# A change to a kernel

A Trainium2 kernel in raw Bass. Each change is traced through the code before it is run; then its result is given, and at the end why.

## The inputs

The reference program's inputs, by name, type and shape:

~~~text
L0_attn_x: float32 [16, 512, 128]
L0_attn_wave_w: float32 [16, 128]
L0_attn_wave_b: float32 [16]
L0_attn_kernel_w: float32 [512, 128]
L0_attn_kernel_b: float32 [512]
L0_attn_out_w: float32 [128, 128]
L0_ffn_w12: float32 [8, 512, 128]
L0_ffn_w3: float32 [8, 128, 256]
L0_ffn_gate_w: float32 [8, 128]
L0_c: float32 [16, 128]
L0_wmod: float32 [128, 768]
~~~

## The kernel

This version passes the check below.

~~~python
import concourse.bass as bass
from concourse import mybir
from contextlib import ExitStack
B, L, C = 16, 512, 128
HEADS, D, TAPS, BINS = 8, 16, 32, 64
P = 128
RES = 8
HP = 64
PAIRS = B // 2
NX = L + RES
NG = NX // 8
KROW = BINS + 4
KALL = HEADS * KROW
KHALF = KALL // 2
NV = NX + 2
DO = D + 1
NJ = L // P
TILES = RES * HEADS
UNIT = 2 ** 19
RING = 3
EXPERTS, FF = 8, 256
HALVES = FF // P
NTOK = 512
RPT = NTOK // P
EPS = 1e-5
MAX_FREQ, MIN_FREQ = 16.0, 1.0
def build(nc, x, wave_wT, wave_b, kern_wT, kern_b, out_wT, w12T, w3T, gateT, cT, wmod,
          c_rel, c_bin, c_tok, c_ident, c_iota, out):
    fp32, i32, u32 = mybir.dt.float32, mybir.dt.int32, mybir.dt.uint32
    ALU, ACT, AX = mybir.AluOpType, mybir.ActivationFunctionType, mybir.AxisListType
    def rows(ap, extra):
        return bass.AP(ap.tensor, ap.offset, [list(ap.ap[0])] + [list(e) for e in extra])
    xflat = x.rearrange("b l c -> (b l c)").rearrange("(i p n) -> p i n", i=PAIRS, p=P)
    oflat = out.rearrange("b l c -> (b l c)").rearrange("(i p n) -> i p n", i=PAIRS, p=P)
    modscr = nc.dram_tensor("mod_scratch", [B, 6 * C], fp32, kind="Internal")
    hscr = nc.dram_tensor("h_scratch", [PAIRS, 2 * L * C], fp32, kind="Internal")
    kscr = nc.dram_tensor("k_scratch", [PAIRS, RES, P * KALL], fp32, kind="Internal")
    ctx = ExitStack()
    with ctx:
        def sb(name, shape, dt=fp32):
            return ctx.enter_context(nc.sbuf_tensor(name, shape, dt))
        def pb(name):
            return ctx.enter_context(nc.psum_tensor(name, [P, 512], fp32))
        def sem(name):
            return ctx.enter_context(nc.semaphore(name))
        rel = sb("rel", [P, NV])
        binpos = sb("binpos", [P, BINS - 1])
        tokpos = sb("tokpos", [P, RES])
        ident = sb("ident", [P, P])
        iota = sb("iota", [P, EXPERTS])
        kw = sb("kw", [P, KALL])
        kbias = sb("kbias", [P, KALL])
        ww = sb("ww", [P, 2 * HEADS])
        wbias = sb("wbias", [P, 2 * HEADS])
        ow = sb("ow", [P, C])
        w12 = sb("w12", [P, EXPERTS * 2 * FF])
        w3 = sb("w3", [P, EXPERTS * HALVES, C])
        gw = sb("gw", [P, EXPERTS])
        ct = sb("ct", [P, B])
        cs = sb("cs", [P, B])
        mod = sb("mod", [B, 6 * C])
        msign = sb("msign", [B, C])
        mabs = sb("mabs", [B, C])
        xs = sb("xs", [P, PAIRS, RES * C])
        xc = sb("xc", [P, RES, C])
        mb = sb("mb", [P, 6, C])
        stats = sb("stats", [P, RES, 6])
        mv = sb("mv", [P, 2, RES, 2])
        var = sb("var", [P, RES])
        std = sb("std", [P, RES])
        rstd = sb("rstd", [P, 2, RES])
        mb1 = sb("mb1", [P, 2, C])
        rtmp = sb("rtmp", [P, RES])
        hn = sb("hn", [P, RES, C])
        ht = sb("ht", [P, RES, P])
        h2t = sb("h2t", [P, RES, P])
        xo = sb("xo", [P, RES, C])
        gb = sb("gb", [P, C])
        hjr = sb("hjr", [P, 2 * NJ, C])
        hj = sb("hj", [P, 2 * NJ, HEADS * DO])
        hedge = sb("hedge", [P, 2, C])
        wv = sb("wv", [P, RES, 2 * HEADS])
        freq = sb("freq", [P, RES, HEADS])
        shift = sb("shift", [P, RES, HEADS])
        inv = sb("inv", [P, RES, HEADS])
        pscale = sb("pscale", [P, RES, HEADS])
        pbias = sb("pbias", [P, RES, HEADS])
        dcap = sb("dcap", [P, RES, HEADS])
        ufloor = sb("ufloor", [P, RES, HEADS])
        posf = sb("posf", [P, RES, HEADS])
        left = sb("left", [P, RES, HEADS])
        wtot = sb("wtot", [P, RES, HEADS])
        kn = sb("kn", [P, RES, HEADS, KROW])
        kdiff = sb("kdiff", [P, 2, HEADS, BINS - 1])
        vq = sb("vq", [P, HEADS, BINS - 1])
        vq2 = sb("vq2", [P, 2, HEADS, BINS - 1])
        tq = sb("tq", [P, HEADS, BINS - 1], i32)
        tq2 = sb("tq2", [P, HEADS, BINS - 1], i32)
        tk = sb("tk", [P, HEADS, BINS - 1])
        red = sb("red", [P, HEADS])
        ks = sb("ks", [P, 2, KALL])
        vt = sb("vt", [P, 2, NV])
        xt = sb("xt", [P, 2, NV], i32)
        frac = sb("frac", [P, 2, 2, NV], i32)
        up = sb("up", [P, 2, NX])
        down = sb("down", [P, 2, NX])
        aup = sb("aup", [P, RING, NX])
        adown = sb("adown", [P, RING, NX])
        att = sb("att", [P, 2, 512])
        ys = sb("ys", [P, HEADS, DO])
        clip = sb("clip", [P, HEADS])
        clipl = sb("clipl", [P, HEADS])
        clipr = sb("clipr", [P, HEADS])
        ya = sb("ya", [P, C])
        yb = sb("yb", [P, C])
        yy = sb("yy", [P, RES, C])
        sc = sb("sc", [P, RES, EXPERTS])
        top = sb("top", [P, RES, 8])
        topi = sb("topi", [P, RES, 8], u32)
        topf = sb("topf", [P, RES, 8])
        gd = sb("gd", [P, RES])
        ge = sb("ge", [P, RES])
        g1 = sb("g1", [P, RES])
        g2 = sb("g2", [P, RES])
        gden = sb("gden", [P, RES])
        oh1 = sb("oh1", [P, RES, EXPERTS])
        oh2 = sb("oh2", [P, RES, EXPERTS])
        prob = sb("prob", [P, RES, EXPERTS])
        sh = sb("sh", [P, 2, NTOK])
        hid = sb("hid", [P, 2, HALVES, NTOK])
        acc = sb("acc", [P, RES, C])
        wm = acc[:, 0:6, :].rearrange("p a c -> p (a c)")
        cell = sb("cell", [P, 1])
        pcell = sb("pcell", [P, 1])
        ps = [pb(f"ps{n}") for n in range(8)]
        ps_t, ps_k, ps_y, ps_e, ps_f = ps[0:2], ps[2:4], ps[2], ps[3], [ps[4:6], ps[6:8]]
        s_const, s_mod, s_modst, s_modld = sem("consts_loaded"), sem("mod_done"), sem("mod_stored"), sem("mod_loaded")
        s_silu, s_modps = sem("silu_done"), sem("mod_product")
        s_setup = sem("ones_set")
        s_xc, s_var, s_std, s_h = sem("x_copied"), sem("variance"), sem("deviation"), sem("h_ready")
        s_hst, s_hld, s_hj = sem("h_stored"), sem("h_loaded"), sem("hj_ready")
        s_tp, s_tc = sem("transposed"), sem("transposed_copied")
        s_wps, s_wv, s_tanh, s_par = sem("wave_product"), sem("wave_biased"), sem("tanh_done"), sem("params_ready")
        s_kps, s_kn, s_kst = sem("k_product"), sem("k_ready"), [sem(f"k_stored{n}") for n in range(RES)]
        s_vq, s_kdf, s_w = sem("bin_v_ready"), sem("bin_steps_ready"), sem("tap_counts_read")
        s_ksl = [sem(f"ks_loaded{n}") for n in range(2)]
        s_v, s_cl, s_d, s_up, s_down = sem("v_ready"), sem("v_clamped"), sem("fractions_ready"), sem("up_ready"), sem("down_ready")
        s_aup, s_adown = sem("up_weighted"), sem("down_weighted")
        s_at, s_atc, s_y = sem("a_transposed"), sem("a_copied"), sem("y_product")
        s_yu, s_yy = sem("y_read"), sem("y_ready")
        s_op, s_gp, s_gc, s_gd, s_ge = sem("out_product"), sem("gate_product"), sem("gate_used"), sem("gap_ready"), sem("gap_exp")
        s_f, s_si, s_hid, s_e, s_ac = sem("ff_product"), sem("silu_ready"), sem("hidden_ready"), sem("expert_product"), sem("expert_added")
        s_o, s_out, s_ch = sem("out_ready"), sem("out_stored"), sem("dve_step")
        s_end, s_fin = sem("pass_done"), sem("experts_gated")
        s_m1, s_xr = sem("first_modulation_loaded"), sem("x_in_output")
        AHEAD = 3
        LAST = TILES + 5
        consts = [(rel[:], c_rel), (binpos[:], c_bin), (tokpos[:], c_tok), (ident[:], c_ident), (iota[:], c_iota),
                  (kw[:], kern_wT), (ww[:], wave_wT), (ow[:], out_wT), (gw[:], gateT),
                  (ct[:], cT), (wm, wmod), (w12[:], w12T), (w3[:], w3T.rearrange("k p c -> p k c"))]
        for dst, src, n in ((kbias, kern_b, KALL), (wbias, wave_b, 2 * HEADS)):
            consts.append((dst[:], bass.AP(src.tensor, src.offset, [[0, P], [1, n]])))
        NCONST = 16 * (len(consts) + PAIRS)
        NLN = RES + 1
        block = ctx.enter_context(nc.Block())
        @block.sync
        def _(sp):
            for dst, src in consts:
                sp.dma_start(dst, src).then_inc(s_const, 16)
            for i in range(PAIRS):
                sp.dma_start(xs[:, i, :], xflat[:, i, :]).then_inc(s_const, 16)
            sp.wait_ge(s_mod, 2)
            sp.dma_start(modscr[:, :], mod[:, :]).then_inc(s_modst, 16)
            sp.wait_ge(s_modst, 16)
            def snap(v):
                return v if isinstance(v, int) else sp.snap(v)
            def pinned(ap):
                return bass.AP(ap.tensor, snap(ap.offset), [list(e) for e in ap.ap])
            def first_modulation(i):
                return [pinned(bass.AP(a.tensor, a.offset, [[0, HP], [1, 2 * C]])) for a in (modscr[bass.ds(2 * i + b, 1), :] for b in range(2))]
            def load_first(src):
                for b in range(2):
                    sp.dma_start(mb1[HP * b:HP * b + HP, :, :].rearrange("p a c -> p (a c)"), src[b]).then_inc(s_m1, 16)
            load_first(first_modulation(0))
            def pair(i, more):
                row = [modscr[bass.ds(2 * i + b, 1), :] for b in range(2)]
                row = [pinned(bass.AP(a.tensor, a.offset, [[0, HP], [1, 6 * C]])) for a in row]
                after = first_modulation(i + 1) if more else None
                hall = hscr[bass.ds(i, 1), :]
                hst = pinned(hall.rearrange("o (p n) -> (o p) n", p=P))
                hin = pinned(hall.rearrange("o (q j c) -> (o j) q c", q=2 * NJ, j=P))
                edges = [(b, e, pinned(bass.AP(hall.tensor, hall.offset + (b * L + tok) * C, [[0, HP], [1, C]])))
                         for b in range(2) for e, tok in ((0, 0), (1, L - 1))]
                n_h, n_hst, n_end = snap(i + 1), snap(16 * i + 16), snap(2 * i + 2)
                sp.wait_ge(s_h, n_h)
                sp.dma_start(hst, yy[:, :, :].rearrange("p r c -> p (r c)")).then_inc(s_hst, 16)
                sp.wait_ge(s_hst, n_hst)
                sp.dma_start(hjr[:, :, :], hin).then_inc(s_hld, 16)
                for b, e, src in edges:
                    sp.dma_start(hedge[HP * b:HP * b + HP, e, :], src).then_inc(s_hld, 16)
                sp.wait_ge(s_end, n_end)
                for b in range(2):
                    sp.dma_start(mb[HP * b:HP * b + HP, :, :].rearrange("p a c -> p (a c)"), row[b]).then_inc(s_modld, 16)
                if more:
                    load_first(after)
                n_kst = snap(16 * i + 16)
                def bins_out(r):
                    dst = pinned(kscr[bass.ds(i, 1), r, :].rearrange("o (p n) -> (o p) n", p=P))
                    n_kn = snap(2 * (RES * i + r + 1))
                    sp.wait_ge(s_kn, n_kn)
                    sp.dma_start(dst, kn[:, r, :, :].rearrange("p h k -> p (h k)")).then_inc(s_kst[r], 16)
                def bins_in(r):
                    kr = kscr[bass.ds(i, 1), r, :]
                    src = [pinned(bass.AP(kr.tensor, kr.offset + b * HP * KALL + BINS // 2 + 1, [[KALL - 1, HP], [1, KALL]])) for b in range(2)]
                    if r == 0:
                        sp.wait_ge(s_kst[0], n_kst)
                    if r == 1:
                        for stored in s_kst[1:]:
                            sp.wait_ge(stored, n_kst)
                    if r >= 2:
                        sp.wait_ge(s_adown, snap(TILES * i + HEADS * (r - 1)))
                    for b in range(2):
                        sp.dma_start(ks[HP * b:HP * b + HP, r % 2, :], src[b]).then_inc(s_ksl[r % 2], 16)
                for r in range(RES):
                    bins_out(r)
                    if r == 2:
                        bins_in(0)
                for r in range(1, RES):
                    bins_in(r)
                if not (isinstance(i, int) and i == 0):
                    store(i - 1)
            def store(f):
                dst = pinned(oflat[bass.ds(f, 1), :, :].rearrange("o p n -> (o p) n"))
                sp.wait_ge(s_o, snap(f + 1))
                sp.dma_start(dst, xo[:, :, :].rearrange("p r c -> p (r c)")).then_inc(s_out, 16)
            pair(0, True)
            with sp.Fori(1, PAIRS - 1) as i:
                pair(i, True)
            pair(PAIRS - 1, False)
            store(PAIRS - 1)
            sp.wait_ge(s_out, 16 * PAIRS)
        @block.gpsimd
        def _(pool):
            c_one = ident[:, 0:1]
            pool.wait_ge(s_const, NCONST)
            for q in range(2 * NJ):
                pool.memset(rows(hj[:, q, D:D + 1], [[DO, HEADS]]), 1.0).then_inc(s_setup, 1)
            pool.wait_ge(s_setup, 2 * NJ)
            def pair(i):
                pool.wait_ge(s_end, 2 * i + 2)
                pool.wait_ge(s_hld, 80 * (i + 1))
                pool.tensor_tensor(pcell[:, :], c_one, c_one, ALU.mult)
                for q in range(2 * NJ):
                    pool.tensor_copy(hj[:, q, :].rearrange("p (h d) -> p h d", d=DO)[:, :, 0:D],
                                     hjr[:, q, :].rearrange("p (h d) -> p h d", d=D)).then_inc(s_hj, 1)
                pool.wait_ge(s_par, i + 1)
                for r in range(RES):
                    if r >= 2:
                        pool.wait_ge(s_w, RES * i + r - 1)
                    if r >= 1:
                        pool.wait_ge(s_vq, 2 * (RES * i + r))
                    pool.tensor_tensor(vq[:, :, :], rows(binpos[:, :], [[0, HEADS], [1, BINS - 1]]),
                                       rows(pscale[:, r, :], [[1, HEADS], [0, BINS - 1]]), ALU.mult).then_inc(s_vq, 1)
                    pool.wait_ge(s_vq, 2 * (RES * i + r) + 1)
                    pool.tensor_tensor(vq2[:, r % 2, :, :], vq[:, :, :],
                                       rows(pbias[:, r, :], [[1, HEADS], [0, BINS - 1]]), ALU.add).then_inc(s_vq, 1)
                    pool.wait_ge(s_kn, 2 * (RES * i + r + 1))
                    pool.tensor_tensor(kdiff[:, r % 2, :, :], kn[:, r, :, 3:2 + BINS],
                                       kn[:, r, :, 2:1 + BINS], ALU.subtract).then_inc(s_kdf, 1)
            pair(0)
            with pool.Fori(1, PAIRS) as i:
                pair(i)
        @block.scalar
        def _(act):
            act.wait_ge(s_const, NCONST)
            act.activation(cs[:, :], ct[:, :], ACT.Silu).then_inc(s_silu, 1)
            act.wait_ge(s_modps, 2)
            for n in range(2):
                act.activation(mod[:, n * 384:n * 384 + 384], ps[n][0:B, 0:384], ACT.Copy).then_inc(s_silu, 1)
            def gated(f, t):
                u = (t - 2) // 2
                if t % 2 == 0 and 0 <= u < 2 * EXPERTS * HALVES:
                    act.wait_ge(s_f, 64 * f + 2 * u + 1)
                    if u >= 2:
                        act.wait_ge(s_hid, 32 * f + u - 1)
                    act.activation(sh[:, u % 2, :], ps_f[u % 2][0][:, :], ACT.Silu).then_inc(s_si, 1)
            def fetched(i):
                act.activation(xc[:, :, :].rearrange("p r c -> p (r c)"), xs[:, bass.ds(i, 1), :].rearrange("p o n -> p (o n)"),
                               ACT.Copy).then_inc(s_xc, 1)
            fetched(0)
            act.wait_ge(s_var, 1)
            act.activation(std[:, :], var[:, :], ACT.Sqrt).then_inc(s_std, 1)
            def pair(i, experts, more):
                for n in range(2):
                    act.wait_ge(s_tp, 6 * i + n + 1)
                    act.activation(ht[:, 4 * n:4 * n + 4, :].rearrange("p r t -> p (r t)"), ps_t[n][:, :], ACT.Copy).then_inc(s_tc, 1)
                act.wait_ge(s_end, 2 * i + 2)
                act.wait_ge(s_wv, i + 1)
                act.activation(freq[:, :, :], rows(wv[:, 0, 0:1], [[2, TILES]]), ACT.Tanh, scale=0.5).then_inc(s_tanh, 1)
                act.activation(shift[:, :, :], rows(wv[:, 0, 1:2], [[2, TILES]]), ACT.Tanh).then_inc(s_tanh, 1)
                act.wait_ge(s_par, i + 1)
                def scaled(t):
                    r, h = t // HEADS, t % HEADS
                    if t >= 2:
                        act.wait_ge(s_cl, 2 * (TILES * i + t - 1))
                    act.activation(vt[:, t % 2, :], rel[:, :], ACT.Identity, bias=pbias[:, r, h:h + 1],
                                   scale=pscale[:, r, h:h + 1]).then_inc(s_v, 1)
                def copied(t):
                    act.wait_ge(s_at, TILES * i + t + 1)
                    if t >= 2:
                        act.wait_ge(s_y, TILES * i + t - 1)
                    act.activation(att[:, t % 2, :], ps_t[t % 2][:, :], ACT.Copy).then_inc(s_atc, 1)
                scaled(0)
                scaled(1)
                for t in range(TILES):
                    r, h = t // HEADS, t % HEADS
                    act.wait_ge(s_d, TILES * i + t + 1)
                    if t >= 2:
                        act.wait_ge(s_aup, TILES * i + t - 1)
                    act.activation(up[:, t % 2, :], frac[:, t % 2, 0, 0:NX], ACT.Relu, bias=ufloor[:, r, h:h + 1]).then_inc(s_up, 1)
                    if t >= 2:
                        act.wait_ge(s_adown, TILES * i + t - 1)
                    act.activation(down[:, t % 2, :], frac[:, t % 2, 1, 1:NX + 1], ACT.Relu, bias=dcap[:, r, h:h + 1], scale=-1.0).then_inc(s_down, 1)
                    if t + 2 < TILES:
                        scaled(t + 2)
                    if t >= 2:
                        copied(t - 2)
                    if experts:
                        gated(i - 1, t)
                copied(TILES - 2)
                copied(TILES - 1)
                if experts:
                    for t in range(TILES, LAST):
                        gated(i - 1, t)
                if more:
                    fetched(i + 1)
                for n in range(2):
                    act.wait_ge(s_tp, 6 * i + 2 + n + 1)
                    act.activation(ht[:, 4 * n:4 * n + 4, :].rearrange("p r t -> p (r t)"), ps_t[n][:, :], ACT.Copy).then_inc(s_tc, 1)
                if more:
                    act.wait_ge(s_var, 2 * i + 2)
                    act.activation(std[:, :], var[:, :], ACT.Sqrt).then_inc(s_std, 1)
                if experts:
                    act.wait_ge(s_out, 16 * i)
                act.activation(xo[:, :, :].rearrange("p r c -> p (r c)"), xs[:, bass.ds(i, 1), :].rearrange("p o n -> p (o n)"),
                               ACT.Copy).then_inc(s_xr, 1)
                act.wait_ge(s_var, 2 * i + (3 if more else 2))
                act.activation(std[:, :], var[:, :], ACT.Sqrt).then_inc(s_std, 1)
                for n in range(2):
                    act.wait_ge(s_tp, 6 * i + 4 + n + 1)
                    act.activation(h2t[:, 4 * n:4 * n + 4, :].rearrange("p r t -> p (r t)"), ps_t[n][:, :], ACT.Copy).then_inc(s_tc, 1)
                act.wait_ge(s_gd, i + 1)
                act.activation(ge[:, :], gd[:, :], ACT.Exp).then_inc(s_ge, 1)
            pair(0, False, True)
            with act.Fori(1, PAIRS - 1) as i:
                pair(i, True, True)
            pair(PAIRS - 1, True, False)
            for t in range(LAST):
                gated(PAIRS - 1, t)
        @block.tensor
        def _(pe):
            pe.wait_ge(s_silu, 1)
            for n in range(2):
                nc.tensor.matmul(ps[n][0:B, 0:384], cs[:, :], wm[:, n * 384:n * 384 + 384], start=True, stop=True).then_inc(s_modps, 1)
            pe.wait_ge(s_silu, 3)
            def pair(i, experts):
                def turned(src, n):
                    for r in range(4):
                        last = nc.tensor.transpose(ps_t[n][:, r * P:r * P + P], src[:, 4 * n + r, :], ident[:, :])
                    last.then_inc(s_tp, 1)
                pe.wait_ge(s_h, i + 1)
                if experts:
                    pe.wait_ge(s_gd, i)
                for n in range(2):
                    turned(yy, n)
                pe.wait_ge(s_tc, 6 * i + 2)
                for r in range(RES):
                    last = nc.tensor.matmul(ps_f[1][1][:, r * 16:r * 16 + 16], ht[:, r, :], ww[:, :], start=True, stop=True)
                last.then_inc(s_wps, 1)
                for c in range(2 * RES):
                    cols = slice(KHALF * (c % 2), KHALF * (c % 2) + KHALF)
                    if c >= 2:
                        pe.wait_ge(s_kn, 2 * RES * i + c - 1)
                    nc.tensor.matmul(ps_k[c % 2][:, 0:KHALF], ht[:, c // 2, :], kw[:, cols], start=True, stop=True).then_inc(s_kps, 1)
                pe.wait_ge(s_kn, 2 * RES * (i + 1))
                pe.wait_ge(s_hj, 2 * NJ * (i + 1))
                def weigh(t):
                    r, h = t // HEADS, t % HEADS
                    pe.wait_ge(s_atc, TILES * i + t + 1)
                    if h == 0 and r >= 1:
                        pe.wait_ge(s_yu, RES * i + r)
                    for b in range(2):
                        for j in range(NJ):
                            last = nc.tensor.matmul(ps_y[HP * b:HP * b + HP, h * DO:h * DO + DO],
                                                    att[:, t % 2, j * P + HP * b:j * P + HP * b + HP],
                                                    hj[:, b * NJ + j, h * DO:h * DO + DO], start=(j == 0), stop=(j == NJ - 1))
                    last.then_inc(s_y, 1)
                for t in range(TILES):
                    r = t // HEADS
                    pe.wait_ge(s_aup, TILES * i + t + 1)
                    pe.wait_ge(s_adown, TILES * i + t + 1)
                    if t >= 2:
                        pe.wait_ge(s_atc, TILES * i + t - 1)
                    for j in range(NJ):
                        o = RES - r + j * P
                        dst = ps_t[t % 2][:, j * P:j * P + P]
                        nc.tensor.matmul(dst, aup[:, t % RING, o:o + P], ident[:, :], is_transpose=True, start=True, stop=False)
                        last = nc.tensor.matmul(dst, adown[:, t % RING, o - 1:o - 1 + P], ident[:, :], is_transpose=True, start=False, stop=True)
                    last.then_inc(s_at, 1)
                    if t >= 2:
                        weigh(t - 2)
                    if experts:
                        experts_step(i - 1, t)
                weigh(TILES - 2)
                weigh(TILES - 1)
                if experts:
                    for t in range(TILES, LAST):
                        experts_step(i - 1, t)
                pe.wait_ge(s_yy, RES * (i + 1))
                for n in range(2):
                    turned(yy, n)
                pe.wait_ge(s_tc, 6 * i + 4)
                for r in range(RES):
                    last = nc.tensor.matmul(ps_k[r // 4][:, (r % 4) * C:(r % 4) * C + C], ht[:, r, :], ow[:, :], start=True, stop=True)
                last.then_inc(s_op, 1)
                pe.wait_ge(s_gc, i + 1)
                for n in range(2):
                    turned(hn, n)
                pe.wait_ge(s_tc, 6 * i + 6)
                for r in range(RES):
                    last = nc.tensor.matmul(ps_t[0][:, r * 8:r * 8 + 8], h2t[:, r, :], gw[:, :], start=True, stop=True)
                last.then_inc(s_gp, 1)
            def experts_step(f, t):
                u, part, v, g = t // 2, t % 2, (t - 6) // 4, (t - 6) % 4
                if u < 2 * EXPERTS * HALVES:
                    q, e, k = u // 16, u // 2 % EXPERTS, u % 2
                    if u >= 2 and part == 0:
                        pe.wait_ge(s_hid, 32 * f + u - 1)
                    o = e * 2 * FF + part * FF + k * P
                    nc.tensor.matmul(ps_f[u % 2][part][:, :], w12[:, o:o + P],
                                     h2t[:, RPT * q:RPT * q + RPT, :].rearrange("p r t -> p (r t)"), start=True, stop=True).then_inc(s_f, 1)
                if g < 2 and 0 <= v < 2 * EXPERTS:
                    e = v % EXPERTS
                    if g == 0:
                        pe.wait_ge(s_hid, 32 * f + 2 * v + 2)
                        if v >= 1:
                            pe.wait_ge(s_ac, 64 * f + RPT * v)
                    for m in (2 * g, 2 * g + 1):
                        for k in range(HALVES):
                            last = nc.tensor.matmul(ps_e[:, m * C:m * C + C], hid[:, v % 2, k, m * P:m * P + P],
                                                    w3[:, e * HALVES + k, :], start=(k == 0), stop=(k == HALVES - 1))
                    if g == 1:
                        last.then_inc(s_e, 1)
            pair(0, False)
            with pe.Fori(1, PAIRS) as i:
                pair(i, True)
            for t in range(LAST):
                experts_step(PAIRS - 1, t)
        CHAIN = chain_len()
        @block.vector
        def _(dve):
            n = [0]
            base = [0]
            def link(ins):
                n[0] += 1
                ins.then_inc(s_ch, 1)
                dve.wait_ge(s_ch, base[0] + n[0])
            def fence():
                nc.vector.memset(cell[:, :], 0.0)
            dve.wait_ge(s_silu, 3)
            for a in (1, 4):
                link(nc.vector.tensor_scalar(mod[:, a * C:a * C + C], mod[:, a * C:a * C + C], 1.0, None, ALU.add))
            for a in (2, 5):
                g = mod[:, a * C:a * C + C]
                nc.vector.tensor_scalar(msign[:, :], g, 0.0, 2.0, ALU.is_ge, ALU.mult)
                link(nc.vector.scalar_tensor_tensor(mabs[:, :], g, -1.0, g, ALU.mult, ALU.max))
                link(nc.vector.tensor_scalar(mabs[:, :], mabs[:, :], 0.25, None, ALU.max))
                link(nc.vector.tensor_scalar(msign[:, :], msign[:, :], -1.0, None, ALU.add))
                nc.vector.tensor_tensor(g, msign[:, :], mabs[:, :], ALU.mult).then_inc(s_mod, 1)
                dve.wait_ge(s_mod, 1 if a == 2 else 2)
            setup = n[0]
            nc.vector.memset(cell[:, :], 0.0).then_inc(s_end, 2)
            def experts_step(f, t):
                u, v = (t - 3) // 2, (t - 8) // 4
                if t % 2 == 1 and 0 <= u < 2 * EXPERTS * HALVES:
                    dve.wait_ge(s_si, 32 * f + u + 1)
                    dve.wait_ge(s_f, 64 * f + 2 * u + 2)
                    if u >= 4:
                        dve.wait_ge(s_e, 16 * f + u // 2 - 1)
                    nc.vector.tensor_tensor(hid[:, u // 2 % 2, u % 2, :], sh[:, u % 2, :], ps_f[u % 2][1][:, :], ALU.mult).then_inc(s_hid, 1)
                if t % 4 == 0 and 0 <= v < 2 * EXPERTS:
                    q, e = v // EXPERTS, v % EXPERTS
                    dve.wait_ge(s_e, 16 * f + v + 1)
                    if e:
                        dve.wait_ge(s_ac, 64 * f + RPT * v)
                    for m in range(RPT):
                        r = q * RPT + m
                        o = ps_e[:, m * C:m * C + C]
                        if e == 0:
                            nc.vector.tensor_scalar(acc[:, r, :], o, prob[:, r, 0:1], None, ALU.mult).then_inc(s_ac, 1)
                        else:
                            nc.vector.scalar_tensor_tensor(acc[:, r, :], o, prob[:, r, e:e + 1], acc[:, r, :], ALU.mult, ALU.add).then_inc(s_ac, 1)
            def finished(f):
                dve.wait_ge(s_ac, 64 * f + 64)
                nc.vector.tensor_tensor(acc[:, :, :], acc[:, :, :], rows(gb[:, :], [[0, RES], [1, C]]), ALU.mult).then_inc(s_fin, 1)
                dve.wait_ge(s_fin, f + 1)
                nc.vector.tensor_tensor(xo[:, :, :], xo[:, :, :], acc[:, :, :], ALU.add).then_inc(s_o, 1)
            def deviations(which, k, src):
                for r in range(RES):
                    ins = nc.vector.bn_stats(stats[:, r, :], src[:, r, :])
                link(ins)
                fence()
                for r in range(RES):
                    ins = nc.vector.bn_aggr(mv[:, which, r, :], stats[:, r, :])
                link(ins)
                nc.vector.tensor_scalar(var[:, :], rows(mv[:, which, 0, 1:2], [[2, RES]]), EPS, None, ALU.add).then_inc(s_var, 1)
                dve.wait_ge(s_std, k)
                y = rstd[:, which, :]
                link(nc.vector.reciprocal(y, std[:, :]))
                link(nc.vector.tensor_tensor(rtmp[:, :], y, y, ALU.mult))
                link(nc.vector.tensor_tensor(rtmp[:, :], rtmp[:, :], var[:, :], ALU.mult))
                link(nc.vector.tensor_scalar(rtmp[:, :], rtmp[:, :], -0.5, 1.5, ALU.mult, ALU.add))
                link(nc.vector.tensor_tensor(y, y, rtmp[:, :], ALU.mult))
            def normed(which, src, dst, scale, bias, done):
                for r in range(RES):
                    ins = nc.vector.tensor_scalar(dst[:, r, :], src[:, r, :], mv[:, which, r, 0:1], rstd[:, which, r:r + 1], ALU.subtract, ALU.mult)
                link(ins)
                link(nc.vector.tensor_tensor(dst[:, :, :], dst[:, :, :], rows(scale, [[0, RES], [1, C]]), ALU.mult))
                nc.vector.tensor_tensor(dst[:, :, :], dst[:, :, :], rows(bias, [[0, RES], [1, C]]), ALU.add).then_inc(done, 1)
            dve.wait_ge(s_xc, 1)
            deviations(0, 1, xc)
            dve.wait_ge(s_m1, 32)
            normed(0, xc, yy, mb1[:, 1, :], mb1[:, 0, :], s_h)
            setup = n[0]
            def pair(i, experts, more):
                n[0] = 0
                base[0] = CHAIN * i + setup
                T0 = TILES * i
                dve.wait_ge(s_wps, i + 1)
                nc.vector.tensor_tensor(wv[:, :, :], ps_f[1][1][:, 0:RES * 16].rearrange("p (r w) -> p r w", w=16),
                                        rows(wbias[:, :], [[0, RES], [1, 2 * HEADS]]), ALU.add).then_inc(s_wv, 1)
                dve.wait_ge(s_tanh, 2 * (i + 1))
                half = (MAX_FREQ - MIN_FREQ) / 2
                link(nc.vector.tensor_scalar(freq[:, :, :], freq[:, :, :], half, MIN_FREQ + half, ALU.mult, ALU.add))
                link(nc.vector.reciprocal(inv[:, :, :], freq[:, :, :]))
                nc.vector.tensor_tensor(left[:, :, :], freq[:, :, :], shift[:, :, :], ALU.mult)
                link(nc.vector.tensor_scalar(pscale[:, :, :], inv[:, :, :], float(UNIT), None, ALU.mult))
                nc.vector.tensor_scalar(pbias[:, :, :], shift[:, :, :], -float(UNIT), 15.5 * UNIT - 1, ALU.mult, ALU.add)
                nc.vector.tensor_scalar(dcap[:, :, :], pscale[:, :, :], -1.0, None, ALU.add)
                link(nc.vector.tensor_scalar(posf[:, :, :], freq[:, :, :], 1.0 / UNIT, None, ALU.mult))
                nc.vector.tensor_scalar(ufloor[:, :, :], pscale[:, :, :], -float(UNIT - 1), 0.0, ALU.add, ALU.min)
                link(nc.vector.tensor_tensor(left[:, :, :], left[:, :, :], rows(tokpos[:, :], [[1, RES], [0, HEADS]]), ALU.add))
                nc.vector.tensor_scalar(left[:, :, :], left[:, :, :], L / 2.0, None, ALU.is_lt).then_inc(s_par, 1)
                def total(r):
                    dve.wait_ge(s_vq, 2 * (RES * i + r + 1))
                    link(nc.vector.tensor_scalar(tq[:, :, :], vq2[:, r % 2, :, :], -1.0, float(TAPS * UNIT - 1), ALU.max, ALU.min))
                    link(nc.vector.tensor_scalar(tq2[:, :, :], tq[:, :, :], 19, None, ALU.arith_shift_right))
                    dve.wait_ge(s_kdf, RES * i + r + 1)
                    link(nc.vector.scalar_tensor_tensor(tk[:, :, :], tq2[:, :, :], 1.0, kdiff[:, r % 2, :, :], ALU.add, ALU.mult))
                    link(nc.vector.reduce_sum(red[:, :], tk[:, :, :], AX.X))
                    nc.vector.scalar_tensor_tensor(wtot[:, r, :], rows(kn[:, r, 0, 1 + BINS:2 + BINS], [[KROW, HEADS]]), float(TAPS), red[:, :],
                                                   ALU.mult, ALU.subtract).then_inc(s_w, 1)
                def clamped(t):
                    dve.wait_ge(s_v, T0 + t + 1)
                    if t >= 1:
                        dve.wait_ge(s_d, T0 + t)
                    nc.vector.tensor_scalar(xt[:, 0, :], vt[:, t % 2, :], -float(UNIT), float((TAPS - 1) * UNIT), ALU.max, ALU.min).then_inc(s_cl, 1)
                    nc.vector.tensor_scalar(xt[:, 1, :], vt[:, t % 2, :], -1.0, float(TAPS * UNIT - 1), ALU.max, ALU.min).then_inc(s_cl, 1)
                def fractions(t):
                    dve.wait_ge(s_cl, 2 * (T0 + t + 1))
                    if t >= 2:
                        dve.wait_ge(s_up, T0 + t - 1)
                        dve.wait_ge(s_down, T0 + t - 1)
                    nc.vector.tensor_scalar(frac[:, t % 2, :, :], xt[:, :, :], UNIT - 1, None, ALU.bitwise_and).then_inc(s_d, 1)
                def weighted(t, part, out_, ready, done):
                    r, h = t // HEADS, t % HEADS
                    dve.wait_ge(ready, T0 + t + 1)
                    if t >= RING:
                        dve.wait_ge(s_at, T0 + t - RING + 1)
                    ins = nc.vector.tensor_tensor(out_[:, t % RING, :].rearrange("p (g k) -> p g k", k=8), part[:, t % 2, :].rearrange("p (g k) -> p g k", k=8),
                                                  rows(ks[:, r % 2, h * KROW:h * KROW + 1], [[1, NG], [0, 8]]), ALU.mult)
                    ins.then_inc(done, 1)
                def combined(r):
                    dve.wait_ge(s_y, T0 + HEADS * (r + 1))
                    if r == 0:
                        dve.wait_ge(s_hld, 80 * (i + 1))
                    dve.wait_ge(s_w, RES * i + r + 1)
                    nc.vector.tensor_tensor(ys[:, :, :], ps_y[:, 0:HEADS * DO].rearrange("p (h d) -> p h d", d=DO),
                                            rows(posf[:, r, :], [[1, HEADS], [0, DO]]), ALU.mult).then_inc(s_yu, 1)
                    dve.wait_ge(s_yu, RES * i + r + 1)
                    link(nc.vector.tensor_tensor(clip[:, :], wtot[:, r, :], rows(ys[:, 0, D:D + 1], [[DO, HEADS]]), ALU.subtract))
                    link(nc.vector.tensor_tensor(clipl[:, :], clip[:, :], left[:, r, :], ALU.mult))
                    link(nc.vector.tensor_tensor(clipr[:, :], clip[:, :], clipl[:, :], ALU.subtract))
                    v = [a[:, :].rearrange("p (h d) -> p h d", d=D) for a in (ya, yb)]
                    nc.vector.tensor_tensor(v[0], hedge[:, 0, :].rearrange("p (h d) -> p h d", d=D), rows(clipl[:, :], [[1, HEADS], [0, D]]), ALU.mult)
                    link(nc.vector.tensor_tensor(v[1], hedge[:, 1, :].rearrange("p (h d) -> p h d", d=D), rows(clipr[:, :], [[1, HEADS], [0, D]]), ALU.mult))
                    link(nc.vector.tensor_tensor(ya[:, :], ya[:, :], yb[:, :], ALU.add))
                    nc.vector.tensor_tensor(yy[:, r, :].rearrange("p (h d) -> p h d", d=D), v[0], ys[:, :, 0:D], ALU.add).then_inc(s_yy, 1)
                for c in range(2 * RES):
                    dve.wait_ge(s_kps, 2 * RES * i + c + 1)
                    nc.vector.tensor_tensor(rows(kn[:, c // 2, HEADS // 2 * (c % 2), 0:1], [[1, KHALF]]), ps_k[c % 2][:, 0:KHALF],
                                            kbias[:, KHALF * (c % 2):KHALF * (c % 2) + KHALF], ALU.add).then_inc(s_kn, 1)
                    if c in (7, 11, 15):
                        total((c - 7) // 4)
                clamped(0)
                fractions(0)
                for t in range(TILES):
                    r, h = t // HEADS, t % HEADS
                    if t + 1 < TILES:
                        clamped(t + 1)
                    if h == 0:
                        dve.wait_ge(s_ksl[r % 2], 32 * (RES // 2 * i + r // 2 + 1))
                    weighted(t, up, aup, s_up, s_aup)
                    if t + 1 < TILES:
                        fractions(t + 1)
                    weighted(t, down, adown, s_down, s_adown)
                    if h == 3 and r >= 1:
                        combined(r - 1)
                    if h == 4 and r + AHEAD < RES:
                        total(r + AHEAD)
                    if experts:
                        experts_step(i - 1, t)
                if experts:
                    for t in range(TILES, LAST):
                        experts_step(i - 1, t)
                    finished(i - 1)
                combined(RES - 1)
                if more:
                    dve.wait_ge(s_xc, i + 2)
                    deviations(0, 2 * i + 2, xc)
                dve.wait_ge(s_op, i + 1)
                dve.wait_ge(s_modld, 32 * (i + 1))
                for m in range(2):
                    o = ps_k[m][:, :].rearrange("p (r c) -> p r c", c=C)
                    link(nc.vector.tensor_tensor(hn[:, 4 * m:4 * m + 4, :], o, rows(mb[:, 2, :], [[0, 4], [1, C]]), ALU.mult))
                dve.wait_ge(s_xr, i + 1)
                link(nc.vector.tensor_tensor(xo[:, :, :], xo[:, :, :], hn[:, :, :], ALU.add))
                deviations(1, 2 * i + (3 if more else 2), xo)
                normed(1, xo, hn, mb[:, 4, :], mb[:, 3, :], s_gc)
                if more:
                    dve.wait_ge(s_tp, 6 * i + 4)
                    dve.wait_ge(s_m1, 32 * (i + 2))
                    normed(0, xc, yy, mb1[:, 1, :], mb1[:, 0, :], s_h)
                dve.wait_ge(s_gp, i + 1)
                link(nc.vector.tensor_copy(sc[:, :, :], ps_t[0][:, 0:RES * 8].rearrange("p (r e) -> p r e", e=8)))
                fence()
                for r in range(RES):
                    ins = nc.vector.max(top[:, r, :], sc[:, r, :])
                link(ins)
                fence()
                for r in range(RES):
                    ins = nc.vector.max_index(topi[:, r, :], top[:, r, :], sc[:, r, :])
                link(ins)
                nc.vector.tensor_tensor(gd[:, :], rows(top[:, 0, 1:2], [[8, RES]]), rows(top[:, 0, 0:1], [[8, RES]]), ALU.subtract).then_inc(s_gd, 1)
                link(nc.vector.tensor_copy(topf[:, :, :], topi[:, :, :]))
                it = rows(iota[:, :], [[0, RES], [1, EXPERTS]])
                nc.vector.tensor_tensor(oh1[:, :, :], it, rows(topf[:, 0, 0:1], [[8, RES], [0, EXPERTS]]), ALU.is_equal)
                nc.vector.tensor_tensor(oh2[:, :, :], it, rows(topf[:, 0, 1:2], [[8, RES], [0, EXPERTS]]), ALU.is_equal)
                dve.wait_ge(s_ge, i + 1)
                link(nc.vector.tensor_scalar(gden[:, :], ge[:, :], 1.0, None, ALU.add))
                link(nc.vector.reciprocal(g1[:, :], gden[:, :]))
                link(nc.vector.tensor_tensor(g2[:, :], g1[:, :], ge[:, :], ALU.mult))
                nc.vector.tensor_tensor(oh1[:, :, :], oh1[:, :, :], rows(g1[:, :], [[1, RES], [0, EXPERTS]]), ALU.mult)
                link(nc.vector.tensor_tensor(oh2[:, :, :], oh2[:, :, :], rows(g2[:, :], [[1, RES], [0, EXPERTS]]), ALU.mult))
                link(nc.vector.tensor_tensor(prob[:, :, :], oh1[:, :, :], oh2[:, :, :], ALU.add))
                nc.vector.tensor_copy(gb[:, :], mb[:, 5, :]).then_inc(s_end, 2)
                assert n[0] == CHAIN or not more, n[0]
            pair(0, False, True)
            with dve.Fori(1, PAIRS - 1) as i:
                pair(i, True, True)
            pair(PAIRS - 1, True, False)
            for t in range(LAST):
                experts_step(PAIRS - 1, t)
            finished(PAIRS - 1)
def chain_len():
    norm = 2 + 5 + 2
    params = 5
    bins = RES * 4
    tiles = 0
    combine = RES * 5
    tail = 3
    gate = 3 + 1 + 3 + 2
    return 2 * norm + params + bins + tiles + combine + tail + gate
def kernel(**inputs):
    import numpy as np
    import concourse.bacc as bacc
    from concourse.bass_utils import run_bass_kernel_spmd as run
    f = np.float32
    g = {k: np.asarray(v) for k, v in inputs.items()}
    p = np.arange(P)
    tok = 8 * (p % HP)
    cols = (BINS * np.arange(HEADS)[:, None] + np.clip(np.arange(KROW) - 2, 0, BINS - 1)[None, :]).reshape(-1)
    arrays = {
        "x": g["L0_attn_x"],
        "wave_wT": g["L0_attn_wave_w"].T, "wave_b": g["L0_attn_wave_b"],
        "kern_wT": g["L0_attn_kernel_w"].T[:, cols], "kern_b": g["L0_attn_kernel_b"][cols],
        "out_wT": g["L0_attn_out_w"].T,
        "w12T": g["L0_ffn_w12"].reshape(EXPERTS * 2 * FF, C).T,
        "w3T": g["L0_ffn_w3"].transpose(0, 2, 1).reshape(EXPERTS * HALVES, P, C),
        "gateT": g["L0_ffn_gate_w"].T, "cT": g["L0_c"].T, "wmod": g["L0_wmod"],
        "c_rel": (np.arange(NV)[None, :] - 8 - tok[:, None]).astype(f),
        "c_bin": np.broadcast_to(8 * np.arange(1, BINS) - L // 2, (P, BINS - 1)).astype(f),
        "c_tok": (tok[:, None] + np.arange(RES)[None, :]).astype(f),
        "c_ident": np.eye(P, dtype=f),
        "c_iota": np.broadcast_to(np.arange(EXPERTS), (P, EXPERTS)).astype(f),
    }
    nc = bacc.Bacc("TRN2", target_bir_lowering=False, num_devices=1)
    data, args = {}, []
    for name, a in arrays.items():
        a = np.ascontiguousarray(a)
        data[f"in_{name}"] = a
        args.append(nc.dram_tensor(f"in_{name}", a.shape, mybir.dt.from_np(a.dtype), kind="ExternalInput").ap())
    args.append(nc.dram_tensor("out_0", (B, L, C), mybir.dt.float32, kind="ExternalOutput").ap())
    build(nc, *args)
    r = run(nc, [data], core_ids=[0])
    return r.results[0]["out_0"]
~~~

## The check

Each version is built for the chip and then run in the instruction-level simulator with its race detector on. The run must end, and the outputs must be finite and agree with the reference within bounds. A version can fail by a data race, a semaphore race, a deadlock, NaN or inf, wrong values, a read of memory that it has not written, or a refusal by the build. The simulator fills memory that was never written with NaN and refuses most reads of bytes that still belong to an earlier tile.

## Change 1, to the kernel above

~~~diff
--- before.py
+++ after.py
@@ -312,6 +312,8 @@
                     act.activation(att[:, t % 2, :], ps_t[t % 2][:, :], ACT.Copy).then_inc(s_atc, 1)
                 scaled(0)
                 scaled(1)
+                if more:
+                    fetched(i + 1)
                 for t in range(TILES):
                     r, h = t // HEADS, t % HEADS
                     act.wait_ge(s_d, TILES * i + t + 1)
@@ -332,8 +334,6 @@
                 if experts:
                     for t in range(TILES, LAST):
                         gated(i - 1, t)
-                if more:
-                    fetched(i + 1)
                 for n in range(2):
                     act.wait_ge(s_tp, 6 * i + 2 + n + 1)
                     act.activation(ht[:, 4 * n:4 * n + 4, :].rearrange("p r t -> p (r t)"), ps_t[n][:, :], ACT.Copy).then_inc(s_tc, 1)
@@ -506,6 +506,9 @@
                 dve.wait_ge(s_fin, f + 1)
                 nc.vector.tensor_tensor(xo[:, :, :], xo[:, :, :], acc[:, :, :], ALU.add).then_inc(s_o, 1)
             def deviations(which, k, src):
+                variances(which, src)
+                inverted(which, k)
+            def variances(which, src):
                 for r in range(RES):
                     ins = nc.vector.bn_stats(stats[:, r, :], src[:, r, :])
                 link(ins)
@@ -514,6 +517,7 @@
                     ins = nc.vector.bn_aggr(mv[:, which, r, :], stats[:, r, :])
                 link(ins)
                 nc.vector.tensor_scalar(var[:, :], rows(mv[:, which, 0, 1:2], [[2, RES]]), EPS, None, ALU.add).then_inc(s_var, 1)
+            def inverted(which, k):
                 dve.wait_ge(s_std, k)
                 y = rstd[:, which, :]
                 link(nc.vector.reciprocal(y, std[:, :]))
@@ -621,13 +625,19 @@
                     if experts:
                         experts_step(i - 1, t)
                 if experts:
-                    for t in range(TILES, LAST):
+                    experts_step(i - 1, TILES)
+                if more:
+                    dve.wait_ge(s_xc, i + 2)
+                    variances(0, xc)
+                if experts:
+                    experts_step(i - 1, TILES + 1)
+                combined(RES - 1)
+                if experts:
+                    for t in range(TILES + 2, LAST):
                         experts_step(i - 1, t)
                     finished(i - 1)
-                combined(RES - 1)
                 if more:
-                    dve.wait_ge(s_xc, i + 2)
-                    deviations(0, 2 * i + 2, xc)
+                    inverted(0, 2 * i + 2)
                 dve.wait_ge(s_op, i + 1)
                 dve.wait_ge(s_modld, 32 * (i + 1))
                 for m in range(2):
~~~

### Trace

1. Hunks in order.
- ACT `pair`: `fetched(i + 1)` moves from after the `gated` tail to just after `scaled(1)`. It touches `xc`, `xs`, `s_xc`.
- DVE `deviations` is split into `variances(which, src)` (`stats`, `mv`, `var`, `s_var`) and `inverted(which, k)` (`s_std`, `rstd`, `rtmp`).
- DVE tail of `pair`: the order was experts steps 64..68, `finished`, `combined(7)`, `deviations(0)`. It becomes step 64, `variances(0, xc)`, step 65, `combined(7)`, steps 66..68, `finished`, `inverted(0)`. It touches `ps_y`, `ps_e`, `hid`, `acc`, `xo`, `yy`, `s_yu`, `s_yy`, `s_ac`, `s_o`.

2. Early `fetched`: does it overwrite `xc` while DVE still reads the old pair? The last reader is `normed(0, xc, yy, ...)` in DVE `pair(i-1)`, which increments `s_h`. ACT in `pair(i)` has passed `act.wait_ge(s_end, 2 * i + 2)`. `s_end` starts at 2 and gains 2 per pair, so 2i+2 means pair i-1 ended. For i=0 the reader is the setup `normed`, reached through `s_h` 1, the PE transposes, `s_wps` 1 and `s_wv` 1, and ACT waits for `s_wv`. `act.wait_ge(s_wv, i + 1)` gives the same order for every i, so the buffer is free.

3. Count of `s_xc`: setup gives 1 and `fetched(i+1)` gives i+2. DVE waits for `i + 2`: 2 for i=0, 5 for i=3, 8 for i=6. Pair 7 has `more` False on both sides. One increment occurs per value, so no other increment can meet the wait. The `xs` slice at i+1 was loaded under `NCONST`.

4. The split of `deviations`: is the `link` count unchanged? `variances` has 2 and `inverted` has 5, together 7 as before, and the `normed` part is untouched. `base` and `CHAIN` depend only on the total per pair, so the assertion holds. The setup call and `deviations(1, ...)` run both halves in the same order.

5. `var` and `std` between the halves: could something write `var` between `variances(0)` and `inverted(0)`? Between them stand steps 65..68, `combined(7)` and `finished`, none of which names `var`, `stats`, `mv`, `std` or `rtmp`. ACT reads `var` after `act.wait_ge(s_var, 2 * i + 2)`; counts are 1 at setup, 2i+2 for this one, 2i+3 for `deviations(1)`. DVE cannot reach the later one before `dve.wait_ge(s_std, 2 * i + 2)`. `mv[:, 0]` and `rstd[:, 0]` were last read by the old `normed`. Ordered.

6. Deadlock check, i=1, f=0.
- DVE step 64 is even with v=14: it waits for `s_e` 15, which PE gives at t=63.
- `variances` waits for `s_xc` 3, given by ACT before its tile loop.
- Step 65, u=31, waits for `s_si` 32 (ACT `gated` t=64) and `s_f` 64 (PE t=63 issues u=31, part 1).
- `combined(7)` waits for `s_y` 128, from `weigh(63)`, which PE issues before its tail steps; that needs ACT's `copied(63)`, before ACT's tail.
- PE t=66, v=15, g=0, waits for `s_hid` 32 (step 65) and `s_ac` 60 (step 64), both ahead of `combined(7)` on DVE.
- DVE step 68, v=15, waits for `s_e` 16, which PE gives at t=67.
- `inverted` waits for `s_std` 4; ACT needs `s_tp` 10 first, which PE gives after `s_yy` 16, now met by `combined(7)`.

No cycle appears.

7. `combined(7)` now runs ahead of step 68. Which orders rested on the old sequence? The increment of `s_yy` by `combined(7)` releases PE: `pe.wait_ge(s_yy, RES * (i + 1))`. After it PE runs `turned(yy, n)`, waits for `pe.wait_ge(s_tc, 6 * i + 4)`, then writes `ps_k[r // 4][:, (r % 4) * C:...]`. With `ps_k = ps[2:4]`, rows r=4..7 write `ps[3]`. But `ps_e = ps[3]` too.

8. Who still reads `ps[3]`? DVE step 68, v=15, q=1, e=7: four `scalar_tensor_tensor(acc[:, r, :], o, ...)` with `o = ps_e[:, m * C:m * C + C]`, together the whole 512 columns. In the old order these stood ahead of `combined(7)`, so `s_yy` covered them: the first op of `combined(7)` and its later ones came after on the same queue. Now they come after the `s_yy` increment.

9. Does any other wait hold PE? Follow PE from t=67 at i=1. Its step 67 ends with `last.then_inc(s_e, 1)`, giving 16. Step 68 on PE: u=34 is out of range and g=2, so it does nothing and waits for nothing. Then come `s_yy` 16 and `s_tc` 10. The `s_tc` increments come from ACT's two `ht` copies, each behind only `act.wait_ge(s_tp, 6 * i + 2 + n + 1)`. ACT's waits on `s_var`, `s_out` and `s_xr` come after those copies, and `s_var` is incremented before step 68 anyway. The `s_ac` value 64 from step 68 is awaited only by `finished` on DVE; PE's `s_ac` wait in t=66 is for 60. `pe.wait_ge(s_gc, i + 1)` stands after the `ps_k` writes.

10. Timing does not make an order. After `s_yy`, DVE issues four 128-column reads of `ps[3]`, while PE runs eight transposes, waits for ACT's copies, writes `ps[2]` and then `ps[3]`. DVE may well be earlier in time, but no semaphore says so. The Trainium skill's PSUM page says that a TensorE write and a VectorE read in the same bank and quadrant at once collide, that the hardware does not arbitrate, and that PSUM must be guarded by semaphores per bank. Pairs 1..7 all have the fault; pair 0 has no experts.

11. Remaining places. Reading `ps_y` in `combined(7)` beside PE's tail: t=66, 67 write `ps[3]`, and `ps_y` is `ps[2]`, whose next write waits for `s_yy`. `xo`: `finished(i-1)` precedes SP's store, and ACT's rewrite of `xo` waits for `act.wait_ge(s_out, 16 * i)`. `yy` row 7 is read only after `s_yy`. These hold.

12. Weighing: the early fetch and the split are ordered, and no hang arises. The finding is the reuse of `ps[3]`: the `out_w` product in PE against DVE's last expert read, first at i=1, with nothing between them on any schedule. A detector that works by ordering should report it; wrong values would need DVE to be late. The forecast is a data race on the PSUM bank.

Verdict before the run: it fails with a data race (chance of passing: 7 in 100).

### Result

The version failed with a data race.

~~~text
PsumBankConflict: PSUM bank conflict (core 0): PE WRITE(ps3) and the earlier DVE READ(ps3) both use PSUM bank 3, partitions 0-31, and nothing orders them: the earlier instruction is DVE instruction #1161 and engine PE is only synchronized with DVE instructions through #1157.
Prior Instruction I-10368 : DVE TensorScalarPtr out=[dt.float32@acc_set+896:[[1024, 128], [1, 128]]] in=[dt.float32@ps3_set+384:[[512, 128], [1, 128]], dt.float32@prob_set+63:[[64, 128], [1, 1]], dt.float32@acc_set+896:[[1024, 128], [1, 128]]] op0=AluOpType.mult reverse0=False op1=AluOpType.add reverse1=False apply_transpose=False is_tensor_scalar_addr=False is_scalar_tensor_tensor=True is_tensor_tensor_scan=False negate_second_output=False  update:S[expert_added]++1
Current Instruction I-6636 :  PE Matmult out=[dt.float32@ps3_set:[[512, 128], [1, 128]]] in=[dt.float32@ow_set:[[128, 128], [1, 128]], dt.float32@ht_set+512:[[1024, 128], [1, 128]]] start_tensor_calc=True stop_tensor_calc=True tile_size=(128, 128) tile_position=(0, 0) 
~~~

## Trying a fix

Steps 7 to 9 found it: I-10368, DVE #1161, is the last of step 68's four `ps_e` reads (#1158 to #1161), and PE, synchronized only through #1157, writes row 4 of the out product to ps3 in I-6636.

~~~diff
--- before.py
+++ after.py
@@ -421,4 +421,6 @@
                     turned(yy, n)
                 pe.wait_ge(s_tc, 6 * i + 4)
+                if experts:
+                    pe.wait_ge(s_ac, 64 * i)
                 for r in range(RES):
                     last = nc.tensor.matmul(ps_k[r // 4][:, (r % 4) * C:(r % 4) * C + C], ht[:, r, :], ow[:, :], start=True, stop=True)
~~~

With f = i - 1, step 68 raises `s_ac` to 64f + 64 = 64i, so the new wait puts all four reads before the out product. DVE's step 68 needs `s_e` 16i, already posted by PE at t = 67, so no cycle arises. The next `s_ac` increments need later PE products. The early `combined(7)` stays. A second fault hidden behind the first is the main remaining risk, and looks small. Chance of passing: 93 in 100.

The patched version passed the check.

The run confirms the cure: ordered behind the last expert reads, the out product passes in the simulator; the patched version was not run on a chip. It keeps the early fetch, the split and the moved `combined(RES - 1)`. The wait orders slightly more than needed: rows 0 to 3 write `ps[2]`, so only row 4 onward need wait. Placing it there would keep that overlap with DVE's last reads.

## Why change 1 failed

The rule comes from the code: `ps_e` and `ps_k[1]` are one bank, so PE may reuse it only after DVE's last expert read. Before the change, `finished(i - 1)`, with `dve.wait_ge(s_ac, 64 * f + 64)`, preceded `combined(RES - 1)`, so `s_yy` implied that those reads had completed. By the Trainium skill's PSUM page a chip is exposed; whether the two overlap in time is not run.

The trace in hindsight. Steps 7 to 9 decided it. Step 9 is false in "ACT's waits on `s_var`, `s_out` and `s_xr` come after those copies": ACT increments `s_xr`, and DVE waits for it. The conclusion there stands. Recounted for i = 1, these numbers hold: `s_e` 15 and 16, `s_f` 64, `s_ac` 60, `s_y` 128, `s_tp` 10. The patched version's pass, with the early fetch, the split and the moved `combined(RES - 1)` left in place, supports steps 2 to 6 and 11.

To carry over. When a block that raises a semaphore is moved ahead of other work on its queue, list what its waiter relied on that increment to cover, including PSUM banks shared under two names such as `ps_e` and `ps_k`.
